# A change to a kernel

A Trainium2 kernel in raw Bass. Each change is traced through the code before it is run; then its result is given, and at the end why.

## The inputs

From the reference program:

~~~python
kernel_name = 'mk_gnn_ffn_d4_gnn_r16_c24d12'
~~~

The reference program's inputs, by name, type and shape:

~~~text
x: float32 [3125, 256]
src: int32 [53125]
dst: int32 [53125]
edge_attr_64: float32 [53125, 64]
edge_weight: float32 [53125]
L0_gnn_W: float32 [256, 256]
L0_gnn_b: float32 [256]
L0_gnn_a_src: float32 [1, 8, 32]
L0_gnn_a_trg: float32 [1, 8, 32]
L0_ffn_Wr: float32 [256, 8]
L0_ffn_br: float32 [8]
L0_ffn_W1: float32 [8, 256, 512]
L0_ffn_b1: float32 [8, 512]
L0_ffn_W2: float32 [8, 512, 256]
L0_ffn_b2: float32 [8, 256]
L0_ffn_gamma: float32 [256]
L0_ffn_beta: float32 [256]
L1_gnn_weight: float32 [256, 256]
L1_ffn_router_w1: float32 [256, 128]
L1_ffn_router_b1: float32 [128]
L1_ffn_router_w2: float32 [128, 6]
L1_ffn_router_b2: float32 [6]
L1_ffn_expert_w1: float32 [6, 256, 256]
L1_ffn_expert_b1: float32 [6, 256]
L1_ffn_expert_w2: float32 [6, 256, 256]
L1_ffn_expert_b2: float32 [6, 256]
L1_ffn_expert_w3: float32 [6, 256, 256]
L1_ffn_expert_b3: float32 [6, 256]
L2_gnn_W1: float32 [256, 256]
L2_gnn_b1: float32 [256]
L2_gnn_W2: float32 [256, 256]
L2_gnn_b2: float32 [256]
L2_gnn_W3: float32 [256, 256]
L2_gnn_b3: float32 [256]
L2_ffn_router_w: float32 [32, 256]
L2_ffn_router_b: float32 [32]
L2_ffn_W1: float32 [32, 256, 64]
L2_ffn_b1: float32 [32, 64]
L2_ffn_W2: float32 [32, 64, 256]
L2_ffn_b2: float32 [32, 256]
L3_gnn_W1: float32 [320, 256]
L3_gnn_b1: float32 [256]
L3_gnn_W2: float32 [256, 256]
L3_gnn_b2: float32 [256]
L3_gnn_Wg: float32 [320, 256]
L3_gnn_bg: float32 [256]
L3_gnn_gamma: float32 [256]
L3_gnn_beta: float32 [256]
L3_ffn_gamma: float32 [256]
L3_ffn_beta: float32 [256]
L3_ffn_Wr: float32 [256, 8]
L3_ffn_br: float32 [8]
L3_ffn_W1: float32 [8, 256, 512]
L3_ffn_b1: float32 [8, 512]
L3_ffn_W2: float32 [8, 512, 256]
L3_ffn_b2: float32 [8, 256]
~~~

## The kernel

This version passes the check below. Parts that the changes do not touch are left out, as marked.

~~~python
from contextlib import ExitStack
import concourse.bass as bass
from concourse import mybir
F32 = mybir.dt.float32
I32 = mybir.dt.int32
ALU = mybir.AluOpType
ACT = mybir.ActivationFunctionType
X = mybir.AxisListType.X
RMAX = bass.bass_isa.ReduceOp.max
P = 128
NT = 25
N = P * NT
REAL = 3125
LASTP = REAL - P * (NT - 1)
EC = 128
NCH = 416
ER = 4
D = 256
KD = D // 128
RING = 5
LOT = 8
GR = 16
AL = 6
HEADS, HF = 8, 32
# ... lines 25 to 29 left out
RUN = NCH
# ... lines 31 to 33 left out
CWID = 7 * P
# ... lines 35 to 41 stand in the diff
        self.base = 0
    def at(self, n):
        return n + self.base
    def passed(self, n):
        self.base += n
class Signals:
    def __init__(self, sig):
        self.loaded = sig("loaded")
        self.chain = sig("chain")
        self.act_step = sig("act_step")
        self.pe_step = sig("pe_step")
        self.pool_step = sig("pool_step")
# ... lines 54 to 57 left out
        self.turned = sig("turned")
        self.evicted = sig("evicted")
        self.xn_copied = sig("xn_copied")
        self.stored = sig("stored")
        self.used = sig("used")
        self.one_hot = sig("one_hot")
        self.agg_ready = sig("agg_ready")
# ... lines 65 to 83 left out
        self.var_ready = sig("var_ready")
        self.sd_ready = sig("sd_ready")
        self.scaled = sig("scaled")
# ... lines 87 to 89 left out
        self.steps = steps
        self.count = 0
# ... lines 92 to 96 left out
class Carver:
    def __init__(self, flat):
        self.flat = flat
        self.used = 0
    def take(self, partitions, columns):
        self.used += columns
        return self.flat[0:partitions, self.used - columns:self.used]
# ... lines 104 to 110 left out
def build_in(nc, io, out, ctx):
    def sb(name, shape, dt=F32, c=ctx):
        return c.enter_context(nc.sbuf_tensor(name, shape, dt))
    def sig(name):
        return Signal(ctx.enter_context(nc.semaphore(name)))
    xres = sb("xres", [P, NT, D])
    xn = sb("xn", [P, NT, D])
    featT = sb("featT", [128, KD, N + EC])
    stage = sb("stage", [128, RING, 512])
    ident = sb("ident", [128, 128])
    iota = sb("iota", [EC, EC])
# ... lines 122 to 124 left out
    ew = sb("ew", [EC, NCH])
# ... lines 126 to 129 left out
    ps = ctx.enter_context(nc.psum_tensor("ps", [128, 8, 512], F32))
# ... lines 131 to 138 left out
    gath = [sig(f"gathered{j}") for j in range(AL * ER)]
    tgt_in = [sig(f"targets{h}") for h in range(AL)]
    row_in = [sig(f"target_rows{h}") for h in range(AL)]
    store = [sig(f"row_store{j}") for j in range(RING)]
    wload = [sig(f"weights{e}") for e in range(8)]
# ... lines 144 to 149 left out
    def hold_pool(s, count):
        hold(nc.gpsimd, nc.gpsimd, g.gate_pool, s, count)
    def hold_pe(s, count):
        hold(nc.tensor, nc.tensor, g.gate_pe, s, count)
# ... lines 154 to 159 left out
    def dram(name, shape):
        return nc.dram_tensor(name, shape, F32).ap()
    t_att = dram("t_att", [N, AROW])
    t_tgt = dram("t_tgt", [N + EC, 2 * HEADS])
    t_row = dram("t_row", [N, D])
    t_dst = dram("t_dst", [128, RUN])
    t_cells = dram("t_cells", [N * CW + 128 * RUN, 1])
    t_count = t_cells[0:N * CW, :].rearrange("(s w) a -> s (w a)", w=CW)
# ... lines 168 to 175 stand in the diff
        k, j = merges[m]
# ... lines 177 to 189 left out
        found = keys[:, len(merges) % 2, 0:RUN]
# ... lines 191 to 206 left out
    marked = []
# ... lines 208 to 221 left out
        def _(pool):
            count_edges(pool, many)
            if seen[0] == RUN and not looped:
                looped.append(True)
                add_loops(pool)
    def normalize(tag, src, gamma=None, beta=None, to_xn=False, to_featT=False, table=None, scale=None, add_to_x=False, count=0):
# ... lines 228 to 353 left out
    NLOT = NT // RING
    def lot_of(i):
        return range(RING * i, RING * (i + 1))
    def moments(chain, i, src):
        lot = slice(RING * i, RING * (i + 1))
# ... lines 359 to 370 left out
        lot = slice(RING * i, RING * (i + 1))
# ... lines 372 to 374 left out
    def scales(dve, chain, i, done, offset=True, by=None):
        lot = slice(RING * i, RING * (i + 1))
# ... lines 377 to 383 left out
        if offset:
            nc.vector.scalar_tensor_tensor(nb, mean, -1.0, rstd, ALU.mult, ALU.mult).then_inc(g.scaled.sem, 1)
    def row_of(act, t, src, lots_done):
# ... lines 387 to 392 stand in the diff
            pe.wait_ge(g.evicted.sem, g.evicted.at(t - 1))
# ... lines 394 to 399 left out
    def tiles(load, turn_weights, pe_ops, dve_ops, per, sp_rows=None, feat=featT, extra=False, count=0):
        NL = len(load)
# ... lines 402 to 555 left out
                    def link(ins):
                        after(mark(ins))
# ... lines 558 to 743 left out
    def att_pass(own, hst, shift, top, sums, zeros):
        LOTS = AL
# ... lines 746 to 761 left out
                def _(pool):
                    gathers(pool, t_att, rows, R, g.msg_done)
# ... lines 764 to 889 left out
        g.chain.passed(4 * NL + 6), g.added.passed(3 + NCH), g.evicted.passed(NL)
        for s in (g.msg_done, g.agg_ready):
# ... lines 892 to 911 stand in the diff
                        for j in range(ER):
                            nc.vector.tensor_scalar(hot[:, ER * h + j, :], iota[:], dloc[:, bass.ds(ER * m + j, 1)],
                                                    weight[:, bass.ds(ER * m + j, 1)], ALU.is_equal, ALU.mult).then_inc(g.one_hot.sem, 1)
                    def add(m, i, h, first):
                        for j, b in enumerate(starts(dve, nc.vector, m)):
                            n = ER * m + j
                            dve.wait_ge(g.agg_ready.sem, g.agg_ready.at(n + 1))
                            dve.wait_ge(g.added.sem, g.added.at(1 + n))
# ... lines 920 to 933 stand in the diff
                        pe.wait_ge(gath[j].sem, gath[j].at(16 * i + 16))
                        pe.wait_ge(g.one_hot.sem, g.one_hot.at(n + 1))
# ... lines 936 to 943 left out
                    with pe.Fori(1, NCH // GR) as i:
                        for j in range(GR):
                            body(GR * i + j, i, j, False)
                    for j in range(NCH % GR):
# ... lines 948 to 954 stand in the diff
# ... lines 955 to 982 left out
                def _(pool):
                    nc.gpsimd.partition_all_reduce(top[:, 1, 0:1], top[:, 0, 0:1], EC, RMAX).then_inc(g.pool_step.sem, 1)
                @block.vector
                def _(dve):
                    nc.vector.tensor_tensor(flat(own), flat(own), flat(shift), ALU.subtract).then_inc(g.chain.sem, 1)
                @block.scalar
                def _(act):
                    act.wait_ge(g.chain.sem, g.chain.at(1))
                    nc.scalar.activation(flat(own), flat(own), ACT.Exp)
                    act.wait_ge(g.pool_step.sem, g.pool_step.at(1))
                    nc.scalar.activation(flat(shift), flat(shift), ACT.Exp, bias=top[0:P, 1, 0:1], scale=-1.0).then_inc(g.act_step.sem, 1)
                @block.vector
                def _(dve):
                    dve.wait_ge(g.act_step.sem, g.act_step.at(1))
                    nc.vector.scalar_tensor_tensor(flat(shift), flat(shift), 1e-10, flat(own), ALU.mult, ALU.add)
# ... lines 998 to 1001 left out
                def _(dve):
                    nc.vector.tensor_scalar(deg[:, 1, :], deg[:, 0, :], 1.0, None, ALU.add).then_inc(g.chain.sem, 1)
                    dve.wait_ge(g.act_step.sem, g.act_step.at(1))
                    nc.vector.reciprocal(dinv[:], deg[:, 0, :]).then_inc(g.chain.sem, 1)
                @block.scalar
                def _(act):
                    act.wait_ge(g.chain.sem, g.chain.at(1))
                    nc.scalar.activation(deg[:, 0, :], deg[:, 1, :], ACT.Sqrt).then_inc(g.act_step.sem, 1)
            g.chain.passed(2), g.act_step.passed(1)
    def finish_sums(rw1, rb1, rw2, rb2, rh, L, E, iota_e, many):
        RH = 128
        AB, ABANKS, ZB, HB, LB = 0, 3, 3, 5, 7
        NL = 5
        AHEAD = 2 * RING
        with ExitStack() as c:
            w = sb("fs_w", [128, KD, D], F32, c)
            with nc.Block() as block:
                @block.gpsimd
                def _(pool):
                    nc.gpsimd.iota(iota_e[:], [[1, 32]], base=0, channel_multiplier=0, allow_small_or_imprecise_dtypes=True)
                    count_edges(pool, many)
                @block.sync
                def _(sp):
                    sp.dma_start(w[:], halves(io["L1_gnn_weight"])).then_inc(g.loaded.sem, 16)
                    sp.dma_start(rw1[:], halves(io["L1_ffn_router_w1"])).then_inc(g.loaded.sem, 16)
                    sp.dma_start(rw2[:], io["L1_ffn_router_w2"]).then_inc(g.loaded.sem, 16)
# ... lines 1028 to 1033 stand in the diff
                        if t >= ABANKS:
# ... lines 1035 to 1037 left out
                        mm.then_inc(g.agg_ready.sem, 1)
# ... lines 1039 to 1101 left out
    def convolutions():
# ... lines 1103 to 1106 left out
        with ExitStack() as c:
# ... lines 1108 to 1133 left out
            with nc.Block() as block:
                @block.gpsimd
                def _(pool):
                    nc.gpsimd.iota(own_head[:], [[1, N]], base=0, channel_multiplier=0, allow_small_or_imprecise_dtypes=True).then_inc(g.pool_step.sem, 1)
# ... lines 1138 to 1256 left out
                def _(dve):
# ... lines 1258 to 1264 left out
                    for l in range(LAYERS):
                        for q, (t0, nt) in enumerate(QUARTERS):
                            for i in range(nt):
# ... lines 1268 to 1275 left out
                                else:
                                    nc.vector.tensor_tensor(xres[:, t, :], xres[:, t, :], h[:, n % 4, :], ALU.add).then_inc(g.chain.sem, 1)
        for n, sem in enumerate(wload):
            sem.passed(16 * ((LOADS * LAYERS - n + CR - 1) // CR))
        g.used.passed(LOADS * LAYERS), g.loaded.passed(32 * LAYERS), g.turned.passed(4 * LAYERS), g.pe_step.passed(4 * LAYERS)
# ... lines 1281 to 1305 stand in the diff
                    sp.dma_start(b[:, D:2 * D], io["L3_gnn_bg"].partition_broadcast(P)).then_inc(g.loaded.sem, 16)
                    for t in range(NT):
                        sp.wait_ge(g.hid_done.sem, g.hid_done.at(t + 1))
                        sp.dma_start(t_edge[P * t:P * (t + 1), :], h[:, t % RING, :]).then_inc(store[t % RING].sem, 16)
                    for j in range(RING):
                        sp.wait_ge(store[j].sem, store[j].at(16 * NLOT))
# ... lines 1312 to 1327 left out
                def _(dve):
                    chain = Chain(dve, g.chain)
                    def biased(t):
                        if t >= RING:
                            dve.wait_ge(store[t % RING].sem, store[t % RING].at(16 * (t // RING)))
                        dve.wait_ge(g.hid_ready.sem, g.hid_ready.at(t + 1))
# ... lines 1334 to 1342 stand in the diff
                            for t in lot_of(i - 2):
                                biased(t)
                        scales(dve, chain, i, i)
                    for t in range(RING * (NLOT - 2), NT):
# ... lines 1347 to 1357 left out
        g.chain.passed(marked.pop()), g.loaded.passed(16 * NL), g.used.passed(NT), g.hid_done.passed(NT), g.hid_ready.passed(NT)
# ... lines 1359 to 1366 stand in the diff
        with ExitStack() as c:
# ... lines 1368 to 1374 left out
            pre = sb("eg_pre", [EC, GE, 2 * D], F32, c)
# ... lines 1376 to 1380 left out
                def _(pool):
                    gathers(pool, t_edge, rows, GE, g.gpre_done)
# ... lines 1383 to 1488 left out
    def finish_gated(gcol, bcol, wr, br, L, E, iota_e):
        with ExitStack() as c:
# ... lines 1491 to 1494 left out
            with nc.Block() as block:
                @block.sync
                def _(sp):
# ... lines 1498 to 1500 left out
                    sp.dma_start(br, io["L3_ffn_br"].partition_broadcast(P)).then_inc(g.loaded.sem, 16)
# ... lines 1502 to 1507 stand in the diff
                    pool.wait_ge(g.loaded.sem, g.loaded.at(16 * NL))
                    for i in range(NLOT):
                        x = xres[:, RING * i:RING * (i + 1), :]
                        nc.gpsimd.tensor_tensor(x, x, gb[:, 1:2, :].to_broadcast([P, RING, D]), ALU.add).then_inc(g.pool_step.sem, 1)
# ... lines 1512 to 1581 left out
    def choose(L, T, E, softmaxes, picks, iota_e, work, load_scale=None, index_out=None, pw=None, many=0):
# ... lines 1583 to 1594 left out
                def link(ins):
                    count[0] += 1
                    ins.then_inc(ch.sem, 1)
                    dve.wait_ge(ch.sem, ch.at(count[0]))
# ... lines 1599 to 1647 left out
            def _(act):
                for at, ap in marks:
                    act.wait_ge(ch.sem, ch.at(at))
                    nc.scalar.activation(ap, ap, ACT.Exp).then_inc(g.act_step.sem, 1)
# ... lines 1652 to 1655 left out
            def _(pool):
                nc.gpsimd.iota(iota_e[:], [[1, 32]], base=0, channel_multiplier=0, allow_small_or_imprecise_dtypes=True)
    def norm_route(raw, w, bias, L, E, iota_e):
# ... lines 1659 to 1661 left out
        with nc.Block() as block:
            @block.gpsimd
            def _(pool):
                nc.gpsimd.iota(iota_e[:], [[1, 32]], base=0, channel_multiplier=0, allow_small_or_imprecise_dtypes=True)
            @block.sync
# ... lines 1667 to 1672 stand in the diff
# ... lines 1673 to 1707 left out
            def _(act):
                deviation(act, 0, 0)
                for i in range(NLOT):
                    if i + 1 < NLOT:
                        deviation(act, i + 1, i + 1)
                    for t in lot_of(i):
                        turned_row(act, t, ZB)
        g.chain.passed(marked.pop()), g.loaded.passed(32), g.pe_step.passed(1), g.staged.passed(1), g.y_ready.passed(1)
        g.xn_copied.passed(NT), g.turned.passed(NT), g.evicted.passed(NT), g.var_ready.passed(NLOT), g.sd_ready.passed(NLOT)
    def two_experts(w1, b1, w2, bias, acc):
        E, F = 2, 4
# ... lines 1719 to 1778 left out
# ... lines 1779 to 1786 stand in the diff
# ... lines 1787 to 1793 left out
# ... lines 1794 to 1816 stand in the diff
                    pe.wait_ge(g.pool_step.sem, g.pool_step.at(1))
                    for q, (t0, t1) in enumerate(halves_):
# ... lines 1819 to 1824 stand in the diff
                        count[0] += 1
                        ins.then_inc(g.chain.sem, 1)
                        dve.wait_ge(g.chain.sem, g.chain.at(count[0]))
# ... lines 1828 to 1861 left out
                    link(nc.vector.tensor_tensor(run[r], run[r], te[:].unsqueeze(1).to_broadcast([P, NT, E]), ALU.add))
# ... lines 1863 to 1871 stand in the diff
        cut = Carver(featT[:].rearrange("p k n -> p (k n)"))
        xd = stage[0:P].rearrange("p r c -> p (r c)")[:, 0:RI * D].rearrange("p (r d) -> p r d", r=RI)
        inT = [cut.take(128, R * P * ((w[0] + 127) // 128)).rearrange("p (r k t) -> p r k t", r=R, t=P) for w in layers]
        pre = [cut.take(P, R * w[1]).rearrange("p (r d) -> p r d", r=R) for w in layers]
# ... lines 1876 to 1887 left out
        turned = [g.turned, g.pre_ready, g.hid_ready]
        in_ready = [g.evicted, g.relu_done, g.hid_done]
# ... lines 1890 to 1913 stand in the diff
            def _(pe):
                pe.wait_ge(g.loaded.sem, g.loaded.at(16 * LD))
                def turn(l):
# ... lines 1917 to 1923 stand in the diff
                            hold_pe(in_ready[l], n)
# ... lines 1925 to 1983 left out
        for q in (turned, in_ready, product, biased):
            for l in range(NLAY):
                q[l].passed(TS)
# ... lines 1987 to 2055 stand in the diff
                    marked.append(chain.count)
                @block.scalar
                def _(act):
                    for i in range(NLOT):
# ... lines 2060 to 2068 stand in the diff
        with ExitStack() as c:
# ... lines 2070 to 2073 left out
            pw = sb("f0_pw", [P, 2, 1], F32, c)
            iota_e = sb("f0_iota", [P, 32], F32, c)
            work = sb("f0_work", [P, 6 * E + 4], F32, c)
# ... lines 2077 to 2086 left out
                def _(sp):
                    sp.dma_start(wr[:], halves(io["L0_ffn_Wr"])).then_inc(g.loaded.sem, 16)
                    sp.dma_start(br[:], io["L0_ffn_br"].partition_broadcast(P)).then_inc(g.loaded.sem, 16)
# ... lines 2090 to 2099 left out
                def _(pe):
                    pe.wait_ge(g.loaded.sem, g.loaded.at(32))
                    pe.wait_ge(g.chain.sem, g.chain.at(3))
                    for k in range(KD):
                        mm = nc.tensor.matmul(ps[0:P, 0, 0:E], mean[:, k, 0:P], wr[:, k, :], start=(k == 0), stop=(k == KD - 1))
                    mm.then_inc(g.turned.sem, 1)
# ... lines 2106 to 2118 left out
                def _(pe):
                    for j in range(2):
                        pe.wait_ge(wload[j].sem, wload[j].at(64))
                        mm = nc.tensor.transpose(ps[:, 0, 4 * j:4 * j + 4], b1rows[:, j, :], ident[0:4, 0:4])
                    mm.then_inc(g.turned.sem, 1)
# ... lines 2124 to 2138 left out
    def ffn1():
        E, RH = 6, 128
# ... lines 2141 to 2147 stand in the diff
                rw1 = sb("f1_rw1", [128, KD, RH], F32, c2)
# ... lines 2149 to 2153 left out
                work = featT[0:P].rearrange("p k n -> p (k n)")
# ... lines 2155 to 2159 left out
            loads = []
# ... lines 2161 to 2176 stand in the diff
                raw = sb("f2_rw", [E, D], F32, c2)
# ... lines 2178 to 2181 left out
                work = featT[0:P].rearrange("p k n -> p (k n)")
# ... lines 2183 to 2189 left out
            loads = [(w1[:].rearrange("p e k h -> p (e k) h"), io["L2_ffn_W1"].rearrange("e (k p) h -> p (e k) h", p=128)),
# ... lines 2191 to 2202 stand in the diff
        with ExitStack() as c:
# ... lines 2204 to 2210 stand in the diff
                wr = sb("f3_wr", [128, KD, E], F32, c2)
# ... lines 2212 to 2214 left out
                work = featT[0:P].rearrange("p k n -> p (k n)")
# ... lines 2216 to 2221 left out
            loads = [(w1[:].rearrange("p e k f -> p (e k) f"), io["L3_ffn_W1"].rearrange("e (k p) f -> p (e k) f", p=128)),
# ... lines 2223 to 2233 stand in the diff
            own = sb("own", [P, NT, HEADS], F32, c)
# ... lines 2235 to 2241 left out
    stages = [
# ... lines 2243 to 2249 stand in the diff
        edge_gated,
# ... lines 2251 to 2261 left out
def kernel(**inputs):
# ... lines 2263 to 2269 left out
    for name in _INS:
# ... lines 2271 to 2279 left out
        io[name] = nc.dram_tensor("in_" + name, a.shape, _mybir.dt.from_np(a.dtype), kind="ExternalInput").ap()
    for name in ("src", "dst"):
        a = _np.ascontiguousarray(arrays["in_" + name].T.reshape(128, RUN))
        arrays[f"in_{name}_run"] = a
        io[name + "_run"] = nc.dram_tensor(f"in_{name}_run", a.shape, _mybir.dt.from_np(a.dtype), kind="ExternalInput").ap()
# ... lines 2285 to 2288 left out
~~~

## The check

Each version is built for the chip and then run in the instruction-level simulator with its race detector on. The run must end, and the outputs must be finite and agree with the reference within bounds. A version can fail by a data race, a semaphore race, a deadlock, NaN or inf, wrong values, a read of memory that it has not written, or a refusal by the build. The simulator fills memory that was never written with NaN and refuses most reads of bytes that still belong to an earlier tile.

## Change 1, to the kernel above

~~~diff
--- before.py
+++ after.py
@@ -35,7 +35,8 @@
 ZC = CW // 8
 SORT = 512
 EARLY_CLEARS = 8
-SUM_COUNTS = 30
+YR = 4
+SUM_COUNTS = 60
 class Signal:
     def __init__(self, sem):
         self.sem = sem
@@ -168,8 +169,7 @@
     t_diag = t_cells[0:N * (CW + 1), :].rearrange("(i w) a -> i (w a)", w=CW + 1)[:, 0:1]
     t_edge = dram("t_edge", [N, 2 * D])
     TSMAX = max(2 * NT + 8, NT + 32) - 1
-    t_disp = dram("t_disp", [TSMAX * P, D])
-    t_back = dram("t_back", [TSMAX * P, D])
+    t_back = dram("t_back", [2 * N + TSMAX * P, D])
     merges = [(k, k >> i) for k in (2 << e for e in range(SORT.bit_length() - 1)) for i in range(1, k.bit_length())]
     looped = []
     def sort_step(dve, keys, m):
@@ -387,6 +387,10 @@
         if t % RING == 0:
             act.wait_ge(g.scaled.sem, g.scaled.at(lots_done + 1))
         nc.scalar.activation(xn[:, t, :], src(t), ACT.Identity, bias=small[:, 6, t:t + 1], scale=small[:, 5, t:t + 1]).then_inc(g.xn_copied.sem, 1)
+    def store_rows(sp):
+        for t in range(NT):
+            sp.wait_ge(g.xn_copied.sem, g.xn_copied.at(t + 1))
+            sp.dma_start(t_row[P * t:P * (t + 1), :], xn[:, t, :]).then_inc(store[t % RING].sem, 16)
     def turn_row(pe, t, bank):
         pe.wait_ge(g.xn_copied.sem, g.xn_copied.at(t + 1))
         if t >= 2:
@@ -892,20 +896,18 @@
             s.passed(NCH)
         for s in (g.turned, g.tile_ready, g.gate_done, g.act_step, g.one_hot):
             s.passed(NL)
-    def edge_pass(tag, table, weight, clear):
+    def edge_pass(tag, table, weight):
         with ExitStack() as c:
             rows = sb(tag + "_rows", [EC, GR, D], F32, c)
             hot = sb(tag + "_hot", [EC, GR, EC], F32, c)
             NL, LOTS = NCH // ER, GR // ER
             BANKS = 8
-            ZF = -(-TSMAX // (2 * RING))
             with nc.Block() as block:
                 @block.gpsimd
                 def _(pool):
                     gathers(pool, table, rows, GR, g.agg_ready)
                 @block.vector
                 def _(dve):
-                    nc.vector.memset(stage[:], 0.0).then_inc(g.act_step.sem, 1)
                     nc.vector.memset(featT[:], 0.0).then_inc(g.added.sem, 1)
                     dve.wait_ge(g.added.sem, g.added.at(1))
                     def one_hots(m, i, h, first):
@@ -920,14 +922,6 @@
                             f = featT[:, :, bass.ds(b, EC)]
                             nc.vector.tensor_tensor(f, f, ps[:, (ER * h + j) % BANKS, 0:KD * EC].rearrange("p (k t) -> p k t", k=KD), ALU.add).then_inc(g.added.sem, 1)
                     steps(dve, NL, LOTS, [(LOTS - 1, one_hots), (0, add)])
-                @block.sync
-                def _(sp):
-                    sp.wait_ge(g.act_step.sem, g.act_step.at(1))
-                    for t in range(0, TSMAX, 2 * RING):
-                        k = min(2 * RING, TSMAX - t)
-                        sp.dma_start(clear[t * P:(t + k) * P, :].rearrange("(k p) d -> p k d", p=P),
-                                     stage[0:P].rearrange("p r (a d) -> p (r a) d", d=D)[:, 0:k, :]).then_inc(g.loaded.sem, 16)
-                    sp.wait_ge(g.loaded.sem, g.loaded.at(16 * ZF))
                 @block.tensor
                 def _(pe):
                     def body(n, i, j, first):
@@ -948,7 +942,6 @@
                         body(NCH - NCH % GR + j, NCH // GR, j, False)
         gathers_passed(GR)
         g.agg_ready.passed(NCH), g.one_hot.passed(NCH), g.added.passed(1 + NCH)
-        g.act_step.passed(1), g.loaded.passed(16 * ZF)
     def turn_back(extra_rows):
         def pe_ops(j, x):
             for k in range(KD):
@@ -1028,6 +1021,7 @@
                     sp.dma_start(rb2[:], io["L1_ffn_router_b2"].partition_broadcast(P)).then_inc(g.loaded.sem, 16)
                     with nc.allow_non_contiguous_dma(reason="128 numbers"):
                         sp.dma_start(rb1[:], io["L1_ffn_router_b1"].rearrange("(p a) -> p a", a=1)).then_inc(g.loaded.sem, 16)
+                    store_rows(sp)
                 @block.tensor
                 def _(pe):
                     def weigh(t):
@@ -1281,25 +1275,18 @@
         g.pool_step.passed(1), g.gate_done.passed(2), g.core_ready.passed(LAYERS), g.relu_done.passed(2 * LAYERS)
         g.agg_ready.passed(4 * NQ * LAYERS), g.evicted.passed(4 * NQ * LAYERS)
         g.y_ready.passed(NT * LAYERS), g.chain.passed(2 * NT * LAYERS)
-    def collect_and_project(slot, TS):
+    def collect_and_project():
         with ExitStack() as c:
-            y = sb("cp_y", [P, GR, D], F32, c)
+            y = sb("cp_y", [P, YR, RING, D], F32, c)
             w = sb("cp_w", [128, KD, 2 * D], F32, c)
             b = sb("cp_b", [P, 2 * D], F32, c)
             h = sb("cp_h", [P, RING, 2 * D], F32, c)
             ZB, HB, HBANKS = 0, 2, 6
             NL = 4
             with nc.Block() as block:
-                @block.gpsimd
-                def _(pool):
-                    for t in range(NT):
-                        j = t % GR
-                        if t >= GR:
-                            pool.wait_ge(g.used.sem, g.used.at(t - GR + 1))
-                        nc.gpsimd.indirect_dma_start(out=y[:, j, :], out_offset=None, in_=t_back[0:TS * P, :],
-                                                     in_offset=bass.IndirectOffsetOnAxis(ap=slot[:, 0, t:t + 1], axis=0)).then_inc(gath[j].sem, 16)
                 @block.sync
                 def _(sp):
+                    load_back(sp, y, 1)
                     sp.dma_start(w[:, :, 0:D], halves(io["L3_gnn_W1"][0:D, :])).then_inc(g.loaded.sem, 16)
                     sp.dma_start(w[:, :, D:2 * D], halves(io["L3_gnn_Wg"][0:D, :])).then_inc(g.loaded.sem, 16)
                     sp.dma_start(b[:, 0:D], io["L3_gnn_b1"].partition_broadcast(P)).then_inc(g.loaded.sem, 16)
@@ -1334,9 +1321,9 @@
                         nc.vector.tensor_tensor(h[:, t % RING, :], ps[:, HB + t % HBANKS, :], b[:], ALU.add).then_inc(g.hid_done.sem, 1)
                     dve.wait_ge(g.loaded.sem, g.loaded.at(16 * NL))
                     for i in range(NLOT):
-                        for t in lot_of(i):
-                            dve.wait_ge(gath[t % GR].sem, gath[t % GR].at(16 * (t // GR + 1)))
-                            nc.vector.scalar_tensor_tensor(xres[:, t, :], y[:, t % GR, :], 0.0, xres[:, t, :], ALU.max, ALU.add).then_inc(g.used.sem, 1)
+                        dve.wait_ge(wload[i % YR].sem, wload[i % YR].at(16 * (i // YR + 1)))
+                        for j, t in enumerate(lot_of(i)):
+                            nc.vector.scalar_tensor_tensor(xres[:, t, :], y[:, i % YR, j, :], 0.0, xres[:, t, :], ALU.max, ALU.add).then_inc(g.used.sem, 1)
                         dve.wait_ge(g.used.sem, g.used.at(RING * (i + 1)))
                         moments(chain, i, lambda t: xres[:, t, :])
                         if i >= 2:
@@ -1359,8 +1346,7 @@
         g.xn_copied.passed(NT), g.turned.passed(NT), g.evicted.passed(NT), g.var_ready.passed(NLOT), g.sd_ready.passed(NLOT), g.scaled.passed(NLOT)
         for s in store:
             s.passed(16 * NLOT)
-        for j in range(GR):
-            gath[j].passed(16 * ((NT - j + GR - 1) // GR))
+        load_back_passed(1)
     def edge_gated():
         DE = 64
         GE = 2 * ER
@@ -1502,6 +1488,7 @@
                     with nc.allow_non_contiguous_dma(reason="512 numbers"):
                         sp.dma_start(gcol[:], io["L3_ffn_gamma"].rearrange("(k p) -> p k", p=128)).then_inc(g.loaded.sem, 16)
                         sp.dma_start(bcol[:], io["L3_ffn_beta"].rearrange("(k p) -> p k", p=128)).then_inc(g.loaded.sem, 16)
+                    store_rows(sp)
                 @block.gpsimd
                 def _(pool):
                     nc.gpsimd.iota(iota_e[:], [[1, 32]], base=0, channel_multiplier=0, allow_small_or_imprecise_dtypes=True)
@@ -1667,6 +1654,7 @@
             def _(sp):
                 sp.dma_start(raw, io["L2_ffn_router_w"]).then_inc(g.loaded.sem, 16)
                 sp.dma_start(bias, io["L2_ffn_router_b"].partition_broadcast(P)).then_inc(g.loaded.sem, 16)
+                store_rows(sp)
             @block.tensor
             def _(pe):
                 pe.wait_ge(g.loaded.sem, g.loaded.at(32))
@@ -1779,8 +1767,9 @@
         for s in (g.hid_ready, g.hid_done):
             s.passed(F * E * (NB + (1 if NT % BT else 0)))
         g.y_ready.passed(NT), g.y_done.passed(NT), g.staged.passed(NT)
-    def dispatch(tag, E, picks, work, slot, expert, leads, TS, loads, many=0):
+    def dispatch(tag, E, picks, work, take_row, put_row, expert, leads, TS, loads, many=0):
         halves_ = ((0, 13), (13, NT))
+        HOT = 10
         with ExitStack() as c:
             upper = sb(tag + "_upper", [P, P], F32, c)
             by_tile = lambda k: work[:, k * NT * E:(k + 1) * NT * E].rearrange("p (t e) -> p t e", e=E)
@@ -1794,23 +1783,33 @@
             pos = sb(tag + "_pos", [P, picks, NT], F32, c)
             ecmp = stage[0:1].rearrange("p r c -> p (r c)")[:, 0:TS * E].rearrange("p (s e) -> p s e", e=E)
             ef = sb(tag + "_ef", [1, TS], F32, c)
+            tile_i = sb(tag + "_tile_i", [P, picks, NT], I32, c)
+            tile_f = sb(tag + "_tile_f", [P, picks, NT], F32, c)
+            ids = sb(tag + "_ids", [P, picks, NT], F32, c)
+            spare = sb(tag + "_spare", [P, TS], F32, c)
+            back = sb(tag + "_back", [P, 3, TS], F32, c)
+            pairs = NT * picks
+            lots = [range(m, min(m + HOT, pairs)) for m in range(0, pairs, HOT)]
+            cut = Carver(featT[:].rearrange("p k n -> p (k n)"))
+            by_slot_hot = cut.take(P, 2 * HOT * P).rearrange("p (q m s) -> p q m s", q=2, s=P)
+            by_tile_hot = cut.take(P, pairs * TS).rearrange("p (m s) -> p m s", s=TS)
+            flat = lambda ap: ap[:].rearrange("p k t -> p (k t)")
+            IB = 4
             count = [0]
             with nc.Block() as block:
                 @block.sync
                 def _(sp):
                     for d, s in loads:
                         sp.dma_start(d, s).then_inc(g.loaded.sem, 16)
+                    for s in store:
+                        sp.wait_ge(s.sem, s.at(16 * NLOT))
                 @block.gpsimd
                 def _(pool):
                     nc.gpsimd.affine_select(out=upper[:], in_=ones[0:P, 0:P], pattern=[[1, P]], compare_op=ALU.is_gt, fill=0.0,
                                             base=0, channel_multiplier=-1).then_inc(g.pool_step.sem, 1)
+                    nc.gpsimd.iota(ids[:], [[N, picks], [P, NT]], base=1, channel_multiplier=1, allow_small_or_imprecise_dtypes=True)
+                    nc.gpsimd.iota(spare[:], [[P, TS]], base=picks * N + 1, channel_multiplier=1, allow_small_or_imprecise_dtypes=True).then_inc(g.pool_step.sem, 1)
                     count_edges(pool, many)
-                    pool.wait_ge(g.turned.sem, g.turned.at(2))
-                    for t in range(NT):
-                        for k in range(picks):
-                            nc.gpsimd.indirect_dma_start(out=t_disp[0:TS * P, :], out_offset=bass.IndirectOffsetOnAxis(ap=slot[:, k, t:t + 1], axis=0),
-                                                         in_=xn[:, t, :], in_offset=None).then_inc(g.stored.sem, 16)
-                    pool.wait_ge(g.stored.sem, g.stored.at(16 * NT * picks))
                 @block.tensor
                 def _(pe):
                     pe.wait_ge(g.chain.sem, g.chain.at(1))
@@ -1819,6 +1818,11 @@
                         nc.tensor.matmul(ps[0:P, q, 0:(t1 - t0) * E], upper[:], a[:, t0:t1, :].rearrange("p t e -> p (t e)"), start=True, stop=True)
                         mm = nc.tensor.matmul(ps[0:P, 2 + q, 0:(t1 - t0) * E], ones[0:P, 0:P], a[:, t0:t1, :].rearrange("p t e -> p (t e)"), start=True, stop=True)
                     mm.then_inc(g.turned.sem, 1)
+                    for q, lot in enumerate(lots):
+                        pe.wait_ge(g.one_hot.sem, g.one_hot.at(lot.stop + q + 1))
+                        for m in lot:
+                            mm = nc.tensor.matmul(ps[:, IB, 0:TS], by_slot_hot[:, q % 2, m % HOT, :], by_tile_hot[:, m, :], start=(m == 0), stop=(m == pairs - 1))
+                        mm.then_inc(g.agg_ready.sem, 1)
                 @block.vector
                 def _(dve):
                     def link(ins):
@@ -1863,9 +1867,33 @@
                     for k in range(picks):
                         link(nc.vector.tensor_tensor(run[1 - r], run[r], hot(k), ALU.mult))
                         link(nc.vector.tensor_reduce(pos[:, k, :], run[1 - r], X, ALU.add))
-                    nc.vector.tensor_copy(slot[:], pos[:]).then_inc(g.turned.sem, 1)
-            g.chain.passed(count[0]), g.turned.passed(2), g.pool_step.passed(1), g.stored.passed(16 * NT * picks)
-    def expert_tiles(E, TS, expert, leads, LD, layers, per_tile=0, affine=None):
+                    link(nc.vector.tensor_copy(tile_i[:], pos[:]))
+                    link(nc.vector.tensor_scalar(tile_i[:], tile_i[:], P.bit_length() - 1, None, ALU.logical_shift_right))
+                    link(nc.vector.tensor_copy(tile_f[:], tile_i[:]))
+                    link(nc.vector.scalar_tensor_tensor(pos[:], tile_f[:], -float(P), pos[:], ALU.mult, ALU.add))
+                    dve.wait_ge(g.pool_step.sem, g.pool_step.at(2))
+                    for q, lot in enumerate(lots):
+                        if q >= 2:
+                            dve.wait_ge(g.agg_ready.sem, g.agg_ready.at(q - 1))
+                        nc.vector.tensor_tensor(by_slot_hot[:, q % 2, 0:len(lot), :], iota[:].unsqueeze(1).to_broadcast([P, len(lot), P]),
+                                                flat(pos)[:, lot.start:lot.stop].unsqueeze(2).to_broadcast([P, len(lot), P]), ALU.is_equal).then_inc(g.one_hot.sem, 1)
+                        for m in lot:
+                            nc.vector.tensor_scalar(by_tile_hot[:, m, :], iota[:, 0:TS], flat(tile_f)[:, m:m + 1], flat(ids)[:, m:m + 1], ALU.is_equal, ALU.mult).then_inc(g.one_hot.sem, 1)
+                    dve.wait_ge(g.agg_ready.sem, g.agg_ready.at(len(lots)))
+                    found, fixed, free = (back[:, q, :] for q in range(3))
+                    link(nc.vector.tensor_copy(found, ps[:, IB, 0:TS]))
+                    link(nc.vector.scalar_tensor_tensor(free, found, 0.0, spare[:], ALU.is_equal, ALU.mult))
+                    link(nc.vector.scalar_tensor_tensor(free, found, -1.0, free, ALU.add, ALU.add))
+                    link(nc.vector.tensor_copy(put_row[:], free))
+                    if picks == 2:
+                        link(nc.vector.tensor_scalar(fixed, found, float(N), -float(N), ALU.is_gt, ALU.mult))
+                        link(nc.vector.tensor_tensor(found, found, fixed, ALU.add))
+                    link(nc.vector.tensor_scalar(found, found, -1.0, 0.0, ALU.add, ALU.max))
+                    nc.vector.tensor_copy(take_row[:], found)
+            g.chain.passed(count[0]), g.turned.passed(1), g.pool_step.passed(2), g.one_hot.passed(pairs + len(lots)), g.agg_ready.passed(len(lots))
+            for s in store:
+                s.passed(16 * NLOT)
+    def expert_tiles(E, TS, take_row, put_row, expert, leads, LD, layers, per_tile=0, affine=None):
         NLAY = len(layers)
         R = 4
         RI = LOT
@@ -1890,24 +1918,26 @@
         product = [g.tile_ready, g.core_ready, g.y_ready]
         biased = [g.staged, g.msg_done, g.y_done]
         with nc.Block() as block:
-            @block.sync
-            def _(sp):
-                def rows_in(n, i, j, first):
-                    if not first:
-                        sp.wait_ge(turned[0].sem, turned[0].at(n - RI + 1))
-                    sp.dma_start(xd[:, j, :], t_disp[bass.ds(P * n, P), :]).then_inc(wload[j].sem, 16)
-                steps(sp, TS, RI, [(0, rows_in)])
             @block.gpsimd
             def _(pool):
-                def rows_out(n, i, j, first):
-                    hold_pool(biased[NLAY - 1], n + 1)
-                    pool.dma_start(t_back[bass.ds(P * n, P), :], pre[-1][:, j, :]).then_inc(gath[j].sem, 16)
-                if per_tile:
-                    for n in range(TS):
-                        rows_out(n, n // R, n % R, n < R)
-                        count_edges(pool, per_tile + (1 if n % 6 == 0 else 0))
-                else:
-                    steps(pool, TS, R, [(0, rows_out)])
+                def rows_in(n):
+                    j = n % RI
+                    if n >= RI:
+                        pool.wait_ge(turned[0].sem, turned[0].at(n - RI + 1))
+                    nc.gpsimd.indirect_dma_start(out=xd[:, j, :], out_offset=None, in_=t_row,
+                                                 in_offset=bass.IndirectOffsetOnAxis(ap=take_row[:, n:n + 1], axis=0)).then_inc(gath[R + j].sem, 16)
+                def rows_out(n):
+                    pool.wait_ge(biased[NLAY - 1].sem, biased[NLAY - 1].at(n + 1))
+                    nc.gpsimd.indirect_dma_start(out=t_back, out_offset=bass.IndirectOffsetOnAxis(ap=put_row[:, n:n + 1], axis=0),
+                                                 in_=pre[-1][:, n % R, :], in_offset=None).then_inc(gath[n % R].sem, 16)
+                for n in range(min(RI, TS)):
+                    rows_in(n)
+                for n in range(TS):
+                    if per_tile and n % per_tile == 0:
+                        count_edges(pool, 1)
+                    rows_out(n)
+                    if n + RI < TS:
+                        rows_in(n + RI)
                 for j in range(R):
                     pool.wait_ge(gath[j].sem, gath[j].at(16 * ((TS - j + R - 1) // R)))
             @block.tensor
@@ -1917,7 +1947,7 @@
                     wide = layers[l][0]
                     def f(n, i, j, first):
                         if l == 0:
-                            hold_pe(wload[j], 16 * (i + 1))
+                            hold_pe(gath[R + j], 16 * (i + 1))
                         else:
                             hold_pe(biased[l - 1], n + 1)
                         if not (first and j == 0):
@@ -1987,69 +2017,56 @@
         for j in range(R):
             gath[j].passed(16 * ((TS - j + R - 1) // R))
         for j in range(RI):
-            wload[j].passed(16 * ((TS - j + RI - 1) // RI))
-    def collect(tag, picks, slot, pw, TS, result=None):
+            gath[R + j].passed(16 * ((TS - j + RI - 1) // RI))
+    def load_back(sp, y, picks):
+        for n in range(NLOT * picks):
+            i, k = n // picks, n % picks
+            if n >= YR:
+                sp.wait_ge(g.used.sem, g.used.at(RING * (n - YR + 1)))
+            sp.dma_start(y[:, n % YR, :, :], t_back[k * N + P * RING * i:k * N + P * RING * (i + 1), :].rearrange("(t p) d -> p t d", p=P)).then_inc(wload[n % YR].sem, 16)
+    def load_back_passed(picks):
+        for j in range(YR):
+            wload[j].passed(16 * ((NLOT * picks - j + YR - 1) // YR))
+    def add_back(dve, i, y, pw):
+        for k in range(2):
+            n = 2 * i + k
+            dve.wait_ge(wload[n % YR].sem, wload[n % YR].at(16 * (n // YR + 1)))
+            if k > 0:
+                dve.wait_ge(g.used.sem, g.used.at(RING * n))
+            for j, t in enumerate(lot_of(i)):
+                nc.vector.scalar_tensor_tensor(xres[:, t, :], y[:, n % YR, j, :], pw[:, k, t:t + 1], xres[:, t, :], ALU.mult, ALU.add).then_inc(g.used.sem, 1)
+    def collect(tag, pw, result):
         with ExitStack() as c:
-            y = sb(tag + "_y", [P, GR, D], F32, c)
-            total = NT * picks
+            y = sb(tag + "_y", [P, YR, RING, D], F32, c)
             with nc.Block() as block:
-                @block.gpsimd
-                def _(pool):
-                    for n in range(total):
-                        t, k, j = n // picks, n % picks, n % GR
-                        if n >= GR:
-                            pool.wait_ge(g.used.sem, g.used.at(n - GR + 1))
-                        nc.gpsimd.indirect_dma_start(out=y[:, j, :], out_offset=None, in_=t_back[0:TS * P, :],
-                                                     in_offset=bass.IndirectOffsetOnAxis(ap=slot[:, k, t:t + 1], axis=0)).then_inc(gath[j].sem, 16)
+                @block.sync
+                def _(sp):
+                    load_back(sp, y, 2)
+                    for i in range(NLOT):
+                        sp.wait_ge(g.used.sem, g.used.at(2 * RING * (i + 1)))
+                        sp.dma_start(result[i * RING * P:(i + 1) * RING * P, :].rearrange("(t p) d -> p t d", p=P), xres[:, RING * i:RING * (i + 1), :]).then_inc(g.loaded.sem, 16)
+                    sp.wait_ge(g.loaded.sem, g.loaded.at(16 * NLOT))
                 @block.vector
                 def _(dve):
-                    for n in range(total):
-                        t, k, j = n // picks, n % picks, n % GR
-                        dve.wait_ge(gath[j].sem, gath[j].at(16 * (n // GR + 1)))
-                        if k > 0:
-                            dve.wait_ge(g.used.sem, g.used.at(n))
-                        if pw is not None:
-                            ins = nc.vector.scalar_tensor_tensor(xres[:, t, :], y[:, j, :], pw[:, k, t:t + 1], xres[:, t, :], ALU.mult, ALU.add)
-                        else:
-                            ins = nc.vector.scalar_tensor_tensor(xres[:, t, :], y[:, j, :], 0.0, xres[:, t, :], ALU.max, ALU.add)
-                        ins.then_inc(g.used.sem, 1)
-                if result is not None:
-                    @block.sync
-                    def _(sp):
-                        for t in range(0, NT, RING):
-                            sp.wait_ge(g.used.sem, g.used.at((t + RING) * picks))
-                            sp.dma_start(result[t * P:(t + RING) * P, :].rearrange("(t p) d -> p t d", p=P), xres[:, t:t + RING, :]).then_inc(g.loaded.sem, 16)
-                        sp.wait_ge(g.loaded.sem, g.loaded.at(16 * NT // RING))
-        g.used.passed(total)
-        if result is not None:
-            g.loaded.passed(16 * NT // RING)
-        for j in range(GR):
-            gath[j].passed(16 * ((total - j + GR - 1) // GR))
-    def collect_and_norm(slot, pw, TS):
-        total = 2 * NT
+                    for i in range(NLOT):
+                        add_back(dve, i, y, pw)
+        g.used.passed(2 * NT), g.loaded.passed(16 * NLOT), load_back_passed(2)
+    def collect_and_norm(pw):
         with ExitStack() as c:
-            y = sb("cn_y", [P, GR, D], F32, c)
+            y = sb("cn_y", [P, YR, RING, D], F32, c)
             with nc.Block() as block:
                 @block.gpsimd
                 def _(pool):
                     count_edges(pool, RUN)
                     add_loops(pool)
-                    for n in range(total):
-                        t, k, j = n // 2, n % 2, n % GR
-                        if n >= GR:
-                            pool.wait_ge(g.used.sem, g.used.at(n - GR + 1))
-                        nc.gpsimd.indirect_dma_start(out=y[:, j, :], out_offset=None, in_=t_back[0:TS * P, :],
-                                                     in_offset=bass.IndirectOffsetOnAxis(ap=slot[:, k, t:t + 1], axis=0)).then_inc(gath[j].sem, 16)
+                @block.sync
+                def _(sp):
+                    load_back(sp, y, 2)
                 @block.vector
                 def _(dve):
                     chain = Chain(dve, g.chain)
                     for i in range(NLOT):
-                        for n in range(2 * RING * i, 2 * RING * (i + 1)):
-                            t, k, j = n // 2, n % 2, n % GR
-                            dve.wait_ge(gath[j].sem, gath[j].at(16 * (n // GR + 1)))
-                            if k > 0:
-                                dve.wait_ge(g.used.sem, g.used.at(n))
-                            nc.vector.scalar_tensor_tensor(xres[:, t, :], y[:, j, :], pw[:, k, t:t + 1], xres[:, t, :], ALU.mult, ALU.add).then_inc(g.used.sem, 1)
+                        add_back(dve, i, y, pw)
                         dve.wait_ge(g.used.sem, g.used.at(2 * RING * (i + 1)))
                         moments(chain, i, lambda t: xres[:, t, :])
                         scales(dve, chain, i, i, by=dinv)
@@ -2060,9 +2077,8 @@
                         deviation(act, i, i)
                         for t in lot_of(i):
                             row_of(act, t, lambda t: xres[:, t, :], i)
-        g.chain.passed(marked.pop()), g.used.passed(total), g.xn_copied.passed(NT), g.var_ready.passed(NLOT), g.sd_ready.passed(NLOT), g.scaled.passed(NLOT)
-        for j in range(GR):
-            gath[j].passed(16 * ((total - j + GR - 1) // GR))
+        g.chain.passed(marked.pop()), g.used.passed(2 * NT), load_back_passed(2)
+        g.xn_copied.passed(NT), g.var_ready.passed(NLOT), g.sd_ready.passed(NLOT), g.scaled.passed(NLOT)
     def ffn0():
         E = 8
         CAP = float(-((-REAL * 5) // (4 * E)))
@@ -2141,7 +2157,8 @@
         TS = 2 * NT + E - 1
         with ExitStack() as c:
             pw = sb("f1_pw", [P, 2, NT], F32, c)
-            slot = sb("f1_slot", [P, 2, NT], I32, c)
+            take_row = sb("f1_take", [P, TS], I32, c)
+            put_row = sb("f1_put", [P, TS], I32, c)
             leads = [2 * l for l in reversed(range(3))]
             expert = sb("f1_expert", [1, 3, -(-TS // LOT) * LOT], I32, c)
             with ExitStack() as c2:
@@ -2161,16 +2178,17 @@
             for i in range(3):
                 loads.append((w[i][:].rearrange("p e k f -> p (e k) f"), io[f"L1_ffn_expert_w{i + 1}"].rearrange("e (k p) f -> p (e k) f", p=128)))
                 loads.append((b[i][:].rearrange("p e f -> p (e f)"), io[f"L1_ffn_expert_b{i + 1}"].rearrange("e f -> (e f)").partition_broadcast(128)))
-            dispatch("f1d", E, 2, work, slot, expert, leads, TS, loads, many=15)
-            expert_tiles(E, TS, expert, leads, len(loads),
+            dispatch("f1d", E, 2, work, take_row, put_row, expert, leads, TS, loads, many=36)
+            expert_tiles(E, TS, take_row, put_row, expert, leads, len(loads),
                          [(D, D, (lambda i: lambda e, k: w[i][:, bass.ds(e, 1), k, :].rearrange("p a f -> p (a f)"))(i),
                            (lambda i: lambda e: one_row(b[i], e))(i), ACT.Copy if i == 0 else ACT.Relu) for i in range(3)], per_tile=2)
-            collect_and_norm(slot, pw, TS)
+            collect_and_norm(pw)
     def ffn2():
         E, H = 32, 64
         TS = NT + E - 1
         with ExitStack() as c:
-            slot = sb("f2_slot", [P, 1, NT], I32, c)
+            take_row = sb("f2_take", [P, TS], I32, c)
+            put_row = sb("f2_put", [P, TS], I32, c)
             leads = [2 * l for l in reversed(range(2))]
             expert = sb("f2_expert", [1, 2, -(-TS // LOT) * LOT], I32, c)
             with ExitStack() as c2:
@@ -2191,12 +2209,12 @@
                      (w2[:], io["L2_ffn_W2"].rearrange("e h d -> h e d")),
                      (b1[:].rearrange("p e h -> p (e h)"), io["L2_ffn_b1"].rearrange("e h -> (e h)").partition_broadcast(128)),
                      (b2[:].rearrange("p e d -> p (e d)"), io["L2_ffn_b2"].rearrange("e d -> (e d)").partition_broadcast(128))]
-            dispatch("f2d", E, 1, work, slot, expert, leads, TS, loads)
-            expert_tiles(E, TS, expert, leads, len(loads),
+            dispatch("f2d", E, 1, work, take_row, put_row, expert, leads, TS, loads)
+            expert_tiles(E, TS, take_row, put_row, expert, leads, len(loads),
                          [(D, H, lambda e, k: w1[:, bass.ds(e, 1), k, :].rearrange("p a h -> p (a h)"), lambda e: one_row(b1, e), ACT.Copy),
                           (H, D, lambda e, k: w2[:, bass.ds(e, 1), :].rearrange("p a d -> p (a d)"), lambda e: one_row(b2, e), ACT.Relu)])
             weights.close()
-            collect_and_project(slot, TS)
+            collect_and_project()
     def ffn3():
         E, H = 8, 512
         TS = 2 * NT + E - 1
@@ -2204,7 +2222,8 @@
             gcol = sb("f3_gcol", [128, KD], F32, c)
             bcol = sb("f3_bcol", [128, KD], F32, c)
             pw = sb("f3_pw", [P, 2, NT], F32, c)
-            slot = sb("f3_slot", [P, 2, NT], I32, c)
+            take_row = sb("f3_take", [P, TS], I32, c)
+            put_row = sb("f3_put", [P, TS], I32, c)
             leads = [2 * l for l in reversed(range(2))]
             expert = sb("f3_expert", [1, 2, -(-TS // LOT) * LOT], I32, c)
             with ExitStack() as c2:
@@ -2223,11 +2242,11 @@
                      (w2[:].rearrange("p e k f -> p (e k) f"), io["L3_ffn_W2"].rearrange("e (k p) f -> p (e k) f", p=128)),
                      (b1[:].rearrange("p e f -> p (e f)"), io["L3_ffn_b1"].rearrange("e f -> (e f)").partition_broadcast(128)),
                      (b2[:].rearrange("p e f -> p (e f)"), io["L3_ffn_b2"].rearrange("e f -> (e f)").partition_broadcast(128))]
-            dispatch("f3d", E, 2, work, slot, expert, leads, TS, loads)
-            expert_tiles(E, TS, expert, leads, len(loads),
+            dispatch("f3d", E, 2, work, take_row, put_row, expert, leads, TS, loads)
+            expert_tiles(E, TS, take_row, put_row, expert, leads, len(loads),
                          [(D, H, lambda e, k: w1[:, bass.ds(e, 1), k, :].rearrange("p a f -> p (a f)"), lambda e: one_row(b1, e), ACT.Copy),
                           (H, D, lambda e, k: w2[:, bass.ds(e, 1), k, :].rearrange("p a f -> p (a f)"), lambda e: one_row(b2, e), ACT.Gelu)], affine=(gcol, bcol))
-            collect("f3c", 2, slot, pw, TS, result=out)
+            collect("f3c", pw, out)
     def attention():
         with ExitStack() as c:
             hst = sb("hst", [P, NT, 2 * HEADS], F32, c)
@@ -2243,7 +2262,7 @@
         attention,
         lambda: (normalize("n1", xres, to_xn=True, to_featT=True, count=18), ffn0(),
                  normalize("n2", xn, gamma=io["L0_ffn_gamma"], beta=io["L0_ffn_beta"], add_to_x=True, count=32)),
-        lambda: (normalize("n3", xres, table=t_row, count=24), edge_pass("sum", t_row, weight=ew, clear=t_disp)),
+        lambda: (normalize("n3", xres, table=t_row, count=24), edge_pass("sum", t_row, weight=ew)),
         ffn1,
         lambda: (convolutions(), early.close()),
         ffn2,
~~~

### Trace

1. The hunks in order.
 - Constants: `YR = 4` is new; `SUM_COUNTS` goes 30 → 60.
 - DRAM: `t_disp` is gone; `t_back` grows to `2 * N + TSMAX * P` rows.
 - `store_rows(sp)`: new. Writes `t_row` from `xn` on `store[t % RING]`.
 - `edge_pass`: the `stage` memset, the sync block, and its `act_step` and `loaded` counts go.
 - `finish_sums`, `finish_gated`, `norm_route`: SP calls `store_rows` last.
 - `collect_and_project`: pool gathers replaced by `load_back(sp, y, 1)` at the head of SP; `y` is [P, 4, 5, 256]; DVE waits `wload`.
 - `dispatch`: one-hot matmuls in bank `IB = 4` build `take_row` and `put_row`; new `one_hot`, `agg_ready`, `pool_step` counts; hot tiles in `featT`; SP waits on `store`.
 - `expert_tiles`: pool does indirect rows in (`gath[R + j]`) and rows out (`gath[n % R]`).
 - `load_back`, `add_back`, `collect`, `collect_and_norm`: bulk loads of `t_back` on `wload`, with `used` freeing slots.
 - `ffn1`, `ffn2`, `ffn3`: `slot` becomes `take_row` and `put_row`.

2. `edge_pass`. The removed memset's `act_step` increment had one waiter, the removed SP block, and both `passed` calls go with it. The zeros fed only unused `t_disp` rows, and that table no longer exists. Closed.

3. `store_rows`. Each `store` semaphore takes 5 DMAs, 80 in all. `dispatch` waits `s.at(16 * NLOT)` = 80, then passes 80. Only the full count is tested, and the Trainium skill's DMA page warns that two DMAs in flight on one semaphore can fill a partial count. Each source row waits `xn_copied.at(t + 1)`. The gathers from `t_row` start in the block after `dispatch`, behind this wait. Closed.

4. `dispatch` indices. `ids` = 1 + kN + 128t + p, from 1 to 6400 for two picks. `pos` splits into tile (shift by 7) and remainder. The matmul sums over tokens `by_slot_hot.T @ by_tile_hot`, giving [slot, tile] = id, or 0 for an empty slot. For an empty slot, `put_row` = picks·N + 128·tile + p, at most 6400 + 57·128 − 1, inside `t_back`. For a filled one, `put_row` = id − 1. `take_row` subtracts N for the second pick and clamps at 0. The values are right, granted that every token has its own position, which the left-out lines decide.

5. `dispatch` semaphores. Lot q adds 1 + len(lot) to `one_hot`. After lot 0 that is 11 and PE waits 10 + 0 + 1 = 11; after lot 4 it is 55 and PE waits 50 + 4 + 1. DVE lot 2 reuses half 0 and waits `agg_ready.at(1)`, which lot 0's matmuls raise. Totals passed are 55 and 5. PE waits `pool_step` 1 for `upper`; DVE waits 2, on the iota issued after `ids`. Each counter agrees.

6. Do the hot tiles overwrite live data? `work` is also `featT`. The carve uses 2·10·128 + 50·57 = 5410 of 2·3328 = 6656 columns, so it fits. The last printed reads of `work` are the `hot(k)` products and the `tensor_reduce` of each into `pos`, each followed by a `link` wait before the first one-hot write. `pos`, `tile_f` and `ids` are separate tensors. Closed by `link(nc.vector.tensor_reduce(pos[:, k, :], run[1 - r], X, ALU.add))`.

7. `expert_tiles`. Pool fills slots 0..7, then alternates `rows_out(n)` and `rows_in(n + 8)`. `rows_in(8)` waits `turned[0].at(1)`, met long before tile 0's last layer, whose `biased` count 1 was already awaited. At TS = 56 the last `rows_in` is n = 55, after `rows_out(47)`. `gath[4..11]` lies within 24 semaphores; PE waits 16(i + 1) on `gath[R + j]`. The final pool waits cover every `rows_out`, and destination rows are distinct. No cycle appears.

8. `collect` and `collect_and_norm`. `load_back` with picks 2 issues n = 0..9. Load 4 waits `used.at(5)`, raised by DVE after load 0; load 9 waits `used.at(30)`, after load 5. DVE needs only `wload` for these first uses. In `collect_and_norm`, SP does nothing else. In `collect`, the result stores come after all loads and DVE does not wait for them. Both progress.

9. `collect_and_project`. SP's program begins with `load_back(sp, y, 1)` and only afterwards issues `sp.dma_start(w[:, :, 0:D], ...)`, the second half of `w`, and both halves of `b`: the four increments of `loaded`. With NLOT = 25 // 5 = 5 and picks 1, n runs 0..4. Loads 0 to 3 go out without a wait. For n = 4, `if n >= YR` is true and SP executes `sp.wait_ge(g.used.sem, g.used.at(RING * (n - YR + 1)))`, that is `used` ≥ 5.

10. Can `used` reach 5 with SP standing there? The increments are in the DVE lot loop: `scalar_tensor_tensor(xres[:, t, :], y[:, i % YR, j, :], ...).then_inc(g.used.sem, 1)`. Immediately before that loop stands the unchanged `dve.wait_ge(g.loaded.sem, g.loaded.at(16 * NL))` with `NL = 4`, so 64 is needed. The four DMAs supplying 64 (two halves of `w`, two of `b`) are all behind SP's wait. The closing `g.loaded.passed(16 * NL)` allows no additional load. SP waits for DVE, and DVE waits for DMAs that SP has not issued.

11. Could another engine break the cycle? The old pool block is removed, and the four `loaded` DMAs are printed on SP alone. The only printed source of `used` in this function is the DVE loop, and its passed total is NT = 25, exactly that loop's count. A stale base cannot help, since `at` adds what earlier passes consumed: `collect_and_norm` passes 50 for its 10 loads of 5. The cycle stands on every schedule. The earlier pool-side gathers did not meet it, because SP's weight loads had no wait ahead of them.

12. Remaining places. `y` grows from 16·1024 = 16384 to 4·5·1024 = 20480 bytes per partition; the total is not printed. `SUM_COUNTS`, `many=36` and `per_tile` only alter how edge counting is spread, and `collect_and_norm` still calls `count_edges(pool, RUN)`; the counting code is left out. No certain earlier fault follows from the printed lines.

13. Weighing. Index arithmetic, one-hot counts and pool ordering close. The certain fault is in `ffn2`'s final call: SP blocks on `used` ≥ 5 before issuing weights that DVE requires before its first `used` increment. With five lots and four slots it is met at the fifth load. The forecast is a deadlock in `collect_and_project`.

Verdict before the run: it deadlocks (chance of passing: 3 in 100).

### Result

The version deadlocked.

~~~text
DeadlockException: Deadlock detected!
simulate(): machine quiescent with 17 timeline(s) still parked — deadlock:
  core 0 I-21975: parked on SemWait { wait: SyncWait { sync_type: semaphore, id: 113, ant_name: Some("used"), wait_mode: sem_ge_imm, wait_value: Some(370), wait_reg: None }, receive_overhead_ns: 0 }
  core 0 I-22038: parked on SemWait { wait: SyncWait { sync_type: semaphore, id: 100, ant_name: Some("loaded"), wait_mode: sem_ge_imm, wait_value: Some(560), wait_reg: None }, receive_overhead_ns: 12 }
  core 0 I-22233: parked on SemWait { wait: SyncWait { sync_type: semaphore, id: 100, ant_name: Some("loaded"), wait_mode: sem_ge_imm, wait_value: Some(560), wait_reg: None }, receive_overhead_ns: 11 }
  core 0 I-22426: parked on SemWait { wait: SyncWait { sync_type: semaphore, id: 135, ant_name: Some("var_ready"), wait_mode: sem_ge_imm, wait_value: Some(16), wait_reg: None }, receive_overhead_ns: 8 }
[cut]
~~~

## Trying a fix

Steps 9 and 10 found it: SP waits for `used` 370 (base 365 plus 5), while two waits for `loaded` 560 (base 496 plus 64) need SP's unissued loads. `var_ready` 16 likely follows. The message is cut. SP must issue those four loads before `load_back`'s wait.

~~~diff
--- before.py
+++ after.py
@@ -1287,9 +1287,9 @@
                 @block.sync
                 def _(sp):
-                    load_back(sp, y, 1)
                     sp.dma_start(w[:, :, 0:D], halves(io["L3_gnn_W1"][0:D, :])).then_inc(g.loaded.sem, 16)
                     sp.dma_start(w[:, :, D:2 * D], halves(io["L3_gnn_Wg"][0:D, :])).then_inc(g.loaded.sem, 16)
                     sp.dma_start(b[:, 0:D], io["L3_gnn_b1"].partition_broadcast(P)).then_inc(g.loaded.sem, 16)
                     sp.dma_start(b[:, D:2 * D], io["L3_gnn_bg"].partition_broadcast(P)).then_inc(g.loaded.sem, 16)
+                    load_back(sp, y, 1)
                     for t in range(NT):
                         sp.wait_ge(g.hid_done.sem, g.hid_done.at(t + 1))
~~~

All four `loaded` increments now precede the fifth load's wait, so DVE can use load 0 and raise `used` by 5. Result stores still follow `load_back`; DVE first needs one for tile 5, after `used` has passed 5. Counts and space do not change. The risk is a fault hidden behind the deadlock, in `finish_gated` or `ffn3`, whose dispatch and `collect` had not run. The same helpers passed through `ffn1`, which makes a pass likely. Chance of passing: 86 in 100.

The patched version passed the check.

The pass confirms that the reorder cures the deadlock and that no second fault hid behind it in the simulator; the patched version was not run on a chip. The bulk loads stay, but loads 0 to 3 now queue behind four weight and bias loads. "SP must issue those four loads" is too strong: moving DVE's `loaded` wait to just after its additions for lot 0, still ahead of `biased`, which reads `b`, would also break the cycle. "The same helpers" leaves out `collect`, which `ffn1` does not call.

## Why change 1 failed

The rule is the code's: each queue passes its waits in order, so no wait may depend on an instruction behind it on the same queue. Before the change the gathers that waited on `used` were on the Pool queue, and SP issued its weight and bias loads with no wait ahead. A chip would hang too, since the Trainium skill's hang page lists unsatisfiable semaphore waits as a cause.

The trace in hindsight. The forecast of the trace was right. Step 10 decided it, prepared by step 9's count for load 4, and the pass after the reorder bears both out.

Step 8 is false in "DVE needs only `wload` for these first uses": load 9 needs `used` at 30, so DVE must finish loads 0 to 5, and DVE's additions of loads 1, 3 and 5 also wait on `used` at 5, 15 and 25. DVE raises those itself, so the step's finding of progress stands, and the patched version ran through `collect` as well.

Step 4 rested on left-out lines for unique positions, and step 12 for the edge counting. The patched version's outputs agreed with the reference, so on the check's inputs neither hid a fault.

To carry over. When loads move onto a queue that also issues weight DMAs, and a load waits for a ring slot to be freed, check whether the consumer that frees it first waits for the weights queued behind; compare the number of loads with the ring size, here five against four.
